# A change to a kernel

A Trainium2 kernel in raw Bass. Each change is traced through the code before it is run; then its result is given, and at the end why.

## The inputs

From the reference program:

~~~python
kernel_name = 'mk_seq_preln_d4_jaxref_r8_a78c78'
~~~

The reference program's inputs, by name, type and shape:

~~~text
L0_attn_x: float32 [16, 256, 128]
L0_attn_Wq: float32 [128, 1024]
L0_attn_Wk: float32 [128, 1024]
L0_attn_Wv: float32 [128, 1024]
L0_attn_Wg: float32 [128, 1024]
L0_attn_Wo: float32 [1024, 128]
L0_attn_w1: float32 [128, 342]
L0_attn_w2: float32 [128, 342]
L0_attn_w3: float32 [342, 128]
L0_attn_g_attn: float32 [128]
L0_attn_g_ffn: float32 [128]
L0_ffn_weight: float32 [128, 128]
L0_ffn_bias: float32 [128]
L1_attn_Wq: float32 [128, 128]
L1_attn_bq: float32 [128]
L1_attn_Wk: float32 [128, 128]
L1_attn_bk: float32 [128]
L1_attn_Wv: float32 [128, 128]
L1_attn_bv: float32 [128]
L1_attn_Wo: float32 [128, 128]
L1_attn_bo: float32 [128]
L1_ffn_wg: float32 [128, 8]
L1_ffn_w1: float32 [8, 128, 512]
L1_ffn_b1: float32 [8, 512]
L1_ffn_w2: float32 [8, 512, 128]
L1_ffn_b2: float32 [8, 128]
L2_attn_Wq: float32 [128, 128]
L2_attn_Wk: float32 [128, 128]
L2_attn_Wv: float32 [128, 128]
L2_attn_Wo: float32 [128, 128]
L2_ffn_ln1_g: float32 [128]
L2_ffn_ln1_b: float32 [128]
L2_ffn_w1: float32 [512, 128]
L2_ffn_b1: float32 [512]
L2_ffn_ln2_g: float32 [512]
L2_ffn_ln2_b: float32 [512]
L2_ffn_w2: float32 [128, 512]
L2_ffn_b2: float32 [128]
L3_attn_ln_gamma: float32 [128]
L3_attn_ln_beta: float32 [128]
L3_attn_W_in: float32 [128, 512]
L3_attn_b_in: float32 [512]
L3_attn_conv_w: float32 [4, 256]
L3_attn_conv_b: float32 [256]
L3_attn_W_x: float32 [256, 96]
L3_attn_W_dt: float32 [64, 256]
L3_attn_b_dt: float32 [256]
L3_attn_A_log: float32 [256, 16]
L3_attn_D: float32 [256]
L3_attn_W_out: float32 [256, 128]
L3_attn_b_out: float32 [128]
L3_ffn_router_w: float32 [128, 8]
L3_ffn_router_b: float32 [8]
L3_ffn_w1: float32 [8, 128, 512]
L3_ffn_b1: float32 [8, 512]
L3_ffn_w2: float32 [8, 512, 128]
L3_ffn_b2: float32 [8, 128]
L3_ffn_ln_g: float32 [128]
L3_ffn_ln_b: float32 [128]
~~~

## The kernel

This version passes the check below. Parts that the changes do not touch are left out, as marked.

~~~python
from contextlib import ExitStack
import concourse.bass as bass
import numpy as np
from concourse import mybir
F32 = mybir.dt.float32
BF16 = mybir.dt.bfloat16
I32 = mybir.dt.int32
ALU = mybir.AluOpType
ACT = mybir.ActivationFunctionType
AXX = mybir.AxisListType.X
ds = bass.ds
P = 128
# ... lines 13 to 20 left out
def wait_apart(eng, g, sem, value):
# ... lines 22 to 24 left out
    if eng is g.pool:
# ... lines 26 to 51 left out
def constants():
# ... lines 53 to 62 left out
    after, upto = np.where(u > t, 1.0, 0.0), np.where(u <= t, 1.0, 0.0)
# ... lines 64 to 68 left out
    freq = np.exp(np.arange(0, 8, 2, dtype=np.float32) * np.float32(-np.log(10000.0) / 8))
# ... lines 70 to 88 left out
def halves(ap):
    return ap.rearrange("p (a b) -> p a b", a=2)
def load(nc, g):
# ... lines 92 to 98 left out
    with nc.Block() as block:
        @block.sync
        def _(sp):
            for dst, src in g.first:
# ... lines 103 to 113 left out
        def _(dve):
            dve.wait_ge(g.loaded, 16 * len(g.first))
# ... lines 116 to 122 left out
class Norm:
# ... lines 124 to 130 left out
    def vector(self, dve):
# ... lines 132 to 135 left out
        if self.eps2 is None:
# ... lines 137 to 145 left out
    def gpsimd(self, pool):
# ... lines 147 to 149 left out
        if self.eps2 is not None:
# ... lines 151 to 157 left out
class Finish:
# ... lines 159 to 163 left out
    def vector(self, dve, u, i, s, x_ready):
        g = self.g
        wait_apart(dve, g, x_ready, i + 1)
# ... lines 167 to 175 left out
def gla(nc, g):
# ... lines 177 to 207 left out
    def first(s):
        return isinstance(s, int) and s == 0
# ... lines 210 to 213 left out
    ORDER = [item for step in range(HP) for item in PLAN[step] if item]
# ... lines 215 to 220 left out
    def bank_free(s, item):
# ... lines 222 to 226 left out
        before = ORDER[i]
        if before == "y":
            return y_ready, s - 1
        if before == "r":
            return rqT_ready, s + 1
        kind, c = before[0], int(before[1:] or 0)
        return {"h": (h_ready, s + 1), "z": (z_ready, s * 4 + (c + 1)), "k": (ksq_ready, s * 4 + (c + 1)),
                "q": (qsq_ready, s * 4 + (c + 1)), "v": (v_ready, s * 4 + (c + 1))}[kind]
    def pe_item(pe, s, k, item):
# ... lines 236 to 238 left out
        if not (first(s) and ORDER.index(item) < 2):
            sem, value = bank_free(s, item)
            pe.wait_ge(sem, value)
        kind, c = item[0], int(item[1:] or 0)
        if kind == "h":
# ... lines 244 to 247 left out
        elif kind == "y":
            pe_result(pe, s - 2)
        elif kind == "r":
# ... lines 251 to 254 left out
        else:
            if item == "z0":
                pe.wait_ge(h_ready, s + 1)
            w = {"z": g.Wg, "k": g.Wk, "q": g.Wq, "v": g.Wv}[kind]
            psum = {"z": z_psum, "k": k_psum, "q": q_psum, "v": v_psum}[kind]
# ... lines 260 to 271 left out
    def act_item(act, s, k, item):
# ... lines 273 to 275 left out
        kind, c = item[0], int(item[1:] or 0)
        if kind == "h":
            act.wait_ge(h_psum, s + 1)
            act.activation(hT[k][:, :], PB[:, 0:256], ACT.Copy).then_inc(h_ready, 1)
        if kind == "z":
            act.wait_ge(z_ready, s * 4 + (c + 1))
            act.activation(chunk_out(az, c), chunk_out(az, c), ACT.Exp, scale=-1.0).then_inc(ze_ready, 1)
        if kind == "k" or kind == "q":
            psum, done, summed = (k_psum, ksq_ready, kss_ready) if kind == "k" else (q_psum, qsq_ready, qss_ready)
# ... lines 285 to 287 left out
            elif kind == "q":
# ... lines 289 to 293 left out
        if kind == "r":
            act.wait_ge(r_psum, s + 1)
            act.activation(rqT[k][0:32, :], PB[0:32, 0:256], ACT.Copy).then_inc(rqT_ready, 1)
    def dve_item(dve, s, k, item):
# ... lines 298 to 300 left out
        kind, c = item[0], int(item[1:] or 0)
        if kind == "z":
# ... lines 303 to 307 left out
        if kind == "k" or kind == "q":
            done, summed = (ksq_ready, kss_ready) if kind == "k" else (qsq_ready, qss_ready)
            dve.wait_ge(done, s * 4 + (c + 1))
            dve.tensor_reduce(ss[:, int(kind == "k"), c // 2, (c % 2) * 8:(c % 2 + 1) * 8],
                              sq[:, :].rearrange("p (h d) -> p h d", d=DK), AXX, ALU.add).then_inc(summed, 1)
        if kind == "v":
# ... lines 314 to 320 left out
        if kind == "y":
# ... lines 322 to 331 left out
    def pe_project(pe, s, k, hp):
        ch = slice(hp * P, (hp + 1) * P)
        if hp >= 1 or not first(s):
# ... lines 335 to 339 left out
        if hp >= 1 or not first(s):
# ... lines 341 to 344 left out
    def pe_scores(pe, s, hp):
        b = hp % 2
        pe.wait_ge(qkx_ready, at(s, hp))
        if hp >= 1 or not first(s):
            pe.wait_ge(sc_ready, at(s, hp - 1))
            pe.wait_ge(cr_ready, at(s, hp - 1))
        for t in range(2):
            pe.matmul(SC[t][:, 0:256], km[b][:, t, :], qm[b][:, t, :, :].rearrange("p h t -> p (h t)"),
                      start=True, stop=True)
        for t in range(2):
            pe.matmul(halves(SC[t][0:64, 0:256])[:, :, 64:P], k64[b][:, t, :],
                      q64[b][:, t, :, :], start=True, stop=True)
        pe.matmul(SC[0][:, 256:512], k128[b][:, :], q128[b][:, :, :].rearrange("p h t -> p (h t)"),
                  start=True, stop=True).then_inc(s_psum, 1)
    def pe_context(pe, s, k, hp):
# ... lines 360 to 365 left out
        if hp >= 1 or not first(s):
# ... lines 367 to 381 left out
    def act_exponentials(act, s, hp):
        b = hp % 2
        act.wait_ge(e_psum, at(s, hp))
        if hp >= 2 or not first(s):
# ... lines 386 to 390 left out
    def act_cross(act, s, hp):
        act.wait_ge(sc_ready, at(s, hp))
        act.activation(s0[hp % 2][:, :, P:2 * P], halves(SC[0][:, 256:512]), ACT.Copy).then_inc(cr_ready, 1)
    def dve_factors(dve, s, hp):
# ... lines 395 to 397 left out
        q, kk, e = halves(QK[:, 0:256]), halves(QK[:, 256:512]), ex[b]
# ... lines 399 to 406 left out
    def dve_seen(dve, s, hp):
        b = hp % 2
        wait_apart(dve, g, s_psum, at(s, hp))
        seen = halves(g.seen[:, :])
        dve.copy_predicated(s1[b][:, :, :], seen, halves(SC[1][:, 0:256]))
        dve.copy_predicated(s0[b][:, :, 0:P], seen, halves(SC[0][:, 0:256])).then_inc(sc_ready, 1)
# ... lines 413 to 418 left out
        for step in range(HP):
# ... lines 420 to 426 left out
    def whole(project, one_back, two_back, item, tokens=None):
        def body(eng, s, k, nxt):
            last = isinstance(nxt, int) and nxt == NSEQ
            for step in range(HP):
                plan = [("y" if x == "y" else "") if last else x for x in PLAN[step]]
                project(eng, s, k, step)
                item(eng, nxt, 1 - k, plan[0])
                if step == 0 and tokens and not last:
                    tokens(eng, nxt)
                if step >= 1 or not first(s):
                    one_back(eng, *((s, k, step - 1) if step >= 1 else (s - 1, 1 - k, HP - 1)))
                item(eng, nxt, 1 - k, plan[1])
                if step >= 2 or not first(s):
                    two_back(eng, *((s, k, step - 2) if step >= 2 else (s - 1, 1 - k, HP + step - 2)))
                item(eng, nxt, 1 - k, plan[2])
# ... lines 442 to 460 left out
    with nc.Block() as block:
# ... lines 462 to 483 left out
        def _(pool):
# ... lines 485 to 491 left out
            def scales(s):
                for j, out, summed, bounded, done in ((1, rnk[:, :, :], kss_ready, kmax_ready, rnk_ready),
# ... lines 494 to 497 left out
                    pool.tensor_tensor(out, ss[:, j, :, :], halves(g.neg_half[:, 0:2 * HEADS]), ALU.pow)\
# ... lines 499 to 510 left out
        def _(pe):
            pe.wait_ge(prep, 4)
            pe.wait_ge(zeroed, 3)
            turns(pe, start_of(pe_item),
                  whole(pe_project, lambda e, s, k, hp: pe_scores(e, s, hp), pe_context, pe_item),
                  end_of(lambda e, s, k, hp: pe_scores(e, s, hp), pe_context, pe_result))
    sb.close()
    sig.close()
def swiglu(nc, g):
# ... lines 520 to 534 left out
    hT_psum, hT_ready, ab_psum, e_ready, e1_ready, sig_ready, as_ready, m_ready, o_psum, z_ready, x_ready = (
# ... lines 536 to 541 left out
    with nc.Block() as block:
# ... lines 543 to 548 left out
        def _(dve):
            for w in (g.w1, g.w2):
                dve.tensor_scalar(w[:, :], w[:, :], g.g_ffn[:, 0:1], None, ALU.mult).then_inc(prep, 1)
            with dve.Fori(0, NSEQ // 2) as i:
# ... lines 553 to 576 left out
                for u in U:
                    dve.wait_ge(sig_ready[u], i + 1)
                    dve.tensor_tensor(m[u][:, 0:2, :], e[u][:, 0:2, :], halves(A[u][0:FW, :]), ALU.mult)
                    dve.tensor_tensor(m[u][:, 2, :], e[u][:, 2, :], B[u][0:FW, 0:256], ALU.mult)\
                        .then_inc(as_ready[u], 1)
                for u in U:
                    dve.wait_ge(as_ready[u], i + 1)
                    dve.tensor_tensor(m[u][:, 0:2, :], m[u][:, 0:2, :], halves(C[u][0:FW, :]), ALU.mult)
                    dve.tensor_tensor(m[u][:, 2, :], m[u][:, 2, :], B[u][0:FW, 256:512], ALU.mult)\
                        .then_inc(m_ready[u], 1)
                for u in U:
# ... lines 588 to 592 left out
                    dve.tensor_tensor(g.x[:, seq_cols(s)], z[u][:, :], g.x[:, seq_cols(s)], ALU.add)\
                        .then_inc(x_ready[u], 1)
                for u in U:
                    fin.vector(dve, u, i, i * 2 + u, x_ready[u])
# ... lines 597 to 604 left out
        def _(act):
            with act.Fori(0, NSEQ // 2) as i:
# ... lines 607 to 609 left out
                for u in U:
                    act.wait_ge(ab_psum[u], i + 1)
                    act.activation(e[u][:, 0:2, :], halves(A[u][0:FW, :]), ACT.Exp, scale=-1.0)
# ... lines 613 to 645 left out
    def __init__(self, eng, sems, i, per, items=(0, 1)):
        self.eng, self.sems, self.i, self.per, self.n, self.items = eng, sems, i, per, 0, items
    def step(self, f, apart=None):
# ... lines 649 to 664 left out
def mx_quantise(chain, x, y, amax, sc, z, r, t, n):
# ... lines 666 to 671 left out
    chain.step(lambda u: dve.tensor_reduce(amax[u][:, :], blocks(x[u]), AXX, ALU.max, apply_absolute_value=True))
# ... lines 673 to 698 left out
def mx_linear(nc, g):
    sb, sig = Space(nc, "mx"), Signals(nc, "mx")
# ... lines 701 to 713 left out
    steps, xd_ready, xT_psum, xT_ready, o_psum, x_ready = (
# ... lines 715 to 717 left out
    with nc.Block() as block:
        @block.vector
        def _(dve):
# ... lines 721 to 728 left out
            with dve.Fori(0, NSEQ // 2) as i:
# ... lines 730 to 733 left out
                for u in U:
                    s = i * 2 + u
                    dve.wait_ge(o_psum[u], i + 1)
                    dve.tensor_tensor(g.x[:, seq_cols(s)], O[u][:, 0:256], g.x[:, seq_cols(s)], ALU.add)\
                        .then_inc(x_ready[u], 1)
                for u in U:
                    fin.vector(dve, u, i, i * 2 + u, x_ready[u])
# ... lines 741 to 769 left out
def causal_attention(nc, g):
# ... lines 771 to 782 left out
    mx = [sb(f"mx{u}", [P, 2]) for u in U]
# ... lines 784 to 789 left out
    names = ["xn", "xTp", "xT", "qkp", "vp", "qk", "v", "sp", "sm", "mx", "nmx", "p", "rinv", "pTp", "pT", "cp",
             "cT", "op", "z", "x"]
    (xn_ready, xT_psum, xT_ready, qk_psum, v_psum, qk_ready, v_ready, s_psum, sm_ready, mx_ready, nmx_ready,
     p_ready, rinv_ready, pT_psum, pT_ready, c_psum, cT_ready, o_psum, z_ready, x_ready) = [sig(n, 2) for n in names]
    B = [[g.pb[4 * u + j] for j in range(4)] for u in U]
    with nc.Block() as block:
        @block.vector
        def _(dve):
            norm.vector(dve)
            dve.tensor_scalar(bqs[:, :], g.l1_bq[:, :], QS, None, ALU.mult).then_inc(prep, 1)
            with dve.Fori(0, NSEQ // 2) as i:
# ... lines 801 to 809 left out
                for u in U:
                    dve.wait_ge(sm_ready[u], i + 1)
                    dve.tensor_reduce(mx[u][:, 0:1], sm[u][:, 0:P], AXX, ALU.max)
                    dve.tensor_reduce(mx[u][:, 1:2], sm[u][:, P:3 * P], AXX, ALU.max).then_inc(mx_ready[u], 1)
                for u in U:
                    dve.wait_ge(mx_ready[u], i + 1)
                    dve.tensor_scalar(mx[u][:, :], mx[u][:, :], -1.0, None, ALU.mult).then_inc(nmx_ready[u], 1)
# ... lines 817 to 822 left out
                for u in U:
# ... lines 824 to 833 left out
                    dve.tensor_tensor(g.x[:, seq_cols(s)], z[u][:, :], g.x[:, seq_cols(s)], ALU.add)\
                        .then_inc(x_ready[u], 1)
                for u in U:
                    fin.vector(dve, u, i, i * 2 + u, x_ready[u])
# ... lines 838 to 841 left out
        def _(act):
            act.wait_ge(prep, 1)
            with act.Fori(0, NSEQ // 2) as i:
# ... lines 845 to 852 left out
                for u in U:
                    act.wait_ge(nmx_ready[u], i + 1)
                    act.activation(sm[u][:, 0:P], sm[u][:, 0:P], ACT.Exp, bias=mx[u][:, 0:1],
                                   accum_out=sums[u][:, 0:1])
                    act.activation(sm[u][:, P:3 * P], sm[u][:, P:3 * P], ACT.Exp, bias=mx[u][:, 1:2],
# ... lines 858 to 910 left out
def router(nc, g, name, w, bias, by_weight):
# ... lines 912 to 924 left out
    done, exp_ready, oh_ready, cum_psum, cum_ready = sig("done"), sig("exp"), sig("oh"), sig("cump"), sig("cum")
# ... lines 926 to 939 left out
    with nc.Block() as block:
        @block.vector
        def _(dve):
# ... lines 943 to 960 left out
            step(dve.tensor_reduce(m[:, :], lg3, AXX, ALU.max))
            step(dve.tensor_tensor(pr[:, :, :], lg3, per_tile(m), ALU.subtract))
            dve.wait_ge(exp_ready, 1)
            step(dve.tensor_reduce(s1[:, :], pr[:, :, :], AXX, ALU.add))
            step(dve.reciprocal(s1[:, :], s1[:, :]))
            step(dve.tensor_tensor(pr[:, :, :], pr[:, :, :], per_tile(s1), ALU.mult))
            for oh, top in ((oh1, p1), (oh2, p2)):
                step(dve.tensor_reduce(top[:, :], pr[:, :, :], AXX, ALU.max))
                step(dve.tensor_tensor(tmp[:, :, :], pr[:, :, :], per_tile(top), ALU.is_equal))
                step(dve.tensor_tensor(tmp[:, :, :], tmp[:, :, :], per_expert(g.expert_order[:, :]), ALU.mult))
                step(dve.tensor_reduce(m[:, :], tmp[:, :, :], AXX, ALU.max))
                step(dve.tensor_tensor(oh[:, :, :], tmp[:, :, :], per_tile(m), ALU.is_equal))
                if oh is oh1:
# ... lines 974 to 979 left out
            if by_weight:
# ... lines 981 to 988 left out
                with dve.Fori(0, BITS) as b:
# ... lines 990 to 996 left out
                    with nc.allow_low_precision(reason="counts up to 32 are exact in bf16"):
                        dve.tensor_reduce(hits[:, :], hit[:, :, :].rearrange("p t e -> p e t"), AXX, ALU.add)\
# ... lines 999 to 1062 left out
        def _(pe):
            with pe.Fori(0, NSEQ // 2) as i:
# ... lines 1065 to 1069 left out
                for u in U:
                    pe.wait_ge(xT_ready[u], i + 1)
                    for h in range(2):
                        o = L[u][:, h * E_N:(h + 1) * E_N]
                        ins = pe.matmul(o, xT[u][:, h * P:(h + 1) * P], w[:, :], start=True, stop=bias is None)
                        if bias is not None:
# ... lines 1076 to 1091 left out
def experts(nc, g, name, w1, b1, w2, b2, last):
# ... lines 1093 to 1106 left out
    y_psum, sum_ready, x_ready, st_ready, mv_ready, ve_ready, rs_ready, ln_ready = (
# ... lines 1108 to 1111 left out
    with nc.Block() as block:
# ... lines 1113 to 1166 left out
        def _(dve):
            dve.memset(free[:, :], 0.0).then_inc(y_free, 2)
            with dve.Fori(0, NGROUP) as i:
# ... lines 1170 to 1183 left out
                        else:
                            ins = dve.tensor_scalar(acc[:, t, :], y, coef, None, ALU.mult)
                    ins.then_inc(sum_ready, 1)
                    dve.wait_ge(sum_ready, at(i, e))
                    dve.memset(free[:, :], 0.0).then_inc(y_free, 1)
                dve.wait_ge(b_psum, i + 1)
                dve.tensor_tensor(flat, BB[:, :], flat, ALU.add).then_inc(acc_ready, 1)
                wait_apart(dve, g, acc_ready, i + 1)
                for t in range(GT):
                    ins = dve.bn_stats(st[:, t, :], acc[:, t, :])
                ins.then_inc(st_ready, 1)
                wait_apart(dve, g, st_ready, i + 1)
                for t in range(GT):
                    ins = dve.bn_aggr(mv[:, t, :], st[:, t, :])
                ins.then_inc(mv_ready, 1)
                dve.wait_ge(mv_ready, i + 1)
                if not last:
                    dve.tensor_copy(g.mv[:, ds(i * (GT * 2), GT * 2)], mv[:, :, :].rearrange("p t k -> p (t k)"))
                    dve.tensor_copy(g.x[:, cols], flat).then_inc(x_ready, 1)
                    dve.wait_ge(x_ready, i + 1)
                else:
                    dve.tensor_scalar(ve[:, :], mv[:, :, 1], LN_EPS, None, ALU.add).then_inc(ve_ready, 1)
                    dve.wait_ge(rs_ready, i + 1)
                    for t in range(GT):
                        ins = dve.tensor_scalar(acc[:, t, :], acc[:, t, :], mv[:, t, 0:1], rs[:, t:t + 1],
                                                ALU.subtract, ALU.mult)
                    ins.then_inc(ln_ready, 1)
                    dve.wait_ge(ln_ready, i * 4 + 1)
                    dve.tensor_tensor(acc[:, :, :], acc[:, :, :],
                                      g.l3_ln_g[:, :].unsqueeze(1).broadcast_to([P, GT, P]), ALU.mult)\
                        .then_inc(ln_ready, 1)
                    dve.wait_ge(ln_ready, i * 4 + 2)
                    dve.tensor_tensor(acc[:, :, :], acc[:, :, :],
                                      g.l3_ln_b[:, :].unsqueeze(1).broadcast_to([P, GT, P]), ALU.add)\
                        .then_inc(ln_ready, 1)
                    dve.wait_ge(ln_ready, i * 4 + 3)
                    dve.tensor_tensor(g.x[:, cols], flat, g.x[:, cols], ALU.add).then_inc(ln_ready, 1)
                    dve.wait_ge(ln_ready, i * 4 + 4)
    sb.close()
    sig.close()
def router1(nc, g):
    router(nc, g, "r1", g.r1_w, None, False)
def experts1(nc, g):
    experts(nc, g, "e1", g.e1_w1, g.e1_b1, g.e1_w2, g.e1_b2, False)
def router3(nc, g):
    router(nc, g, "r3", g.r3_w, g.r3_b, True)
def experts3(nc, g):
    experts(nc, g, "e3", g.e3_w1, g.e3_b1, g.e3_w2, g.e3_b2, True)
RH, HD = 16, 8
RP = RH // 2
Q_PARTS, K_PARTS = (0, 0, 1, 0, 2, 1), (0, 1, 0, 2, 0, 1)
def rope_attention(nc, g):
    sb, sig = Space(nc, "ra"), Signals(nc, "ra")
    norm = Norm(g, sb, sig)
    fin = Finish(g, sb, sig, 1)
    SC = float(HD) ** -0.5
    R = range(2)
    base, sel = sb("base", [P, 6, P]), sb("sel", [P, 6, RP, P], BF16)
    max_of, identb = sb("max_of", [P, RP], BF16), sb("identb", [P, P], BF16)
    xn, xT = sb("xn", [P, 2, P]), sb("xT", [P, SEQ])
    qk = sb("qk", [P, 2 * SEQ])
    parts = [sb(f"part{j}", [P, 2 * SEQ], BF16) for j in range(3)]
    kk = [sb(f"k{k}", [P, RP, SEQ], BF16) for k in R]
    qz = [sb(f"q{k}", [P, RP, 2 * SEQ], BF16) for k in R]
    v = [sb(f"v{k}", [P, 2, RH, 32]) for k in R]
    mx, mrest = sb("mx", [P, 2, 2, RP]), sb("mrest", [P, 2, 2, RP])
    mb = sb("mb", [P, 2, 2, 32], BF16)
    neg = sb("neg", [P, 2 * SEQ], BF16)
    pT = [sb(f"pT{b}", [P, 2 * SEQ]) for b in range(4)]
    cs = sb("cs", [P, 4, SEQ])
    rinv = sb("rinv", [P, 2, RH])
    cn, cT = sb("cn", [P, 2, P]), sb("cT", [P, SEQ])
    CT, SB, PR = g.pb[0:2], g.pb[2:4], g.pb[4:8]
    loads, zeroed, built = sig("loads"), sig("zeroed"), sig("built")
    names = ["xn", "xTp", "xT", "qkp", "vp", "v", "rope", "hi", "rest", "mid", "low", "kp", "qp", "kc", "qc", "mp",
             "mx", "mh", "mr", "mm", "ml", "mTp", "neg", "sp", "p", "cp", "c0", "c1", "cTp", "rinv", "cn", "cnTp",
             "cnT", "op", "x"]
    (xn_ready, xT_psum, xT_ready, qk_psum, v_psum, v_ready, rope_ready, hi_ready, rest_ready, mid_ready, low_ready,
     k_psum, q_psum, k_ready, q_ready, m_psum, mx_ready, mh_ready, mrest_ready, mm_ready, ml_ready, mT_psum,
     neg_ready, s_psum, p_ready, c_psum, cs0_ready, cs1_ready, ct_psum, rinv_ready, cn_ready, cnT_psum, cnT_ready,
# ... lines 1264 to 1269 stand in the diff
        if step == 1:
            dve.wait_ge(qk_psum, s + 1)
            if not first(s):
                dve.wait_ge(low_ready, s)
# ... lines 1274 to 1287 stand in the diff
            dve.wait_ge(mh_ready, s + 1)
            for t in range(2):
                ins = dve.scalar_tensor_tensor(out=mrest[:, t, :, :], in0=mx[:, t, :, :], scalar=-1.0,
                                               in1=mb[:, t, :, 0:8], op0=ALU.mult, op1=ALU.subtract)
            ins.then_inc(mrest_ready, 1)
            dve.wait_ge(mrest_ready, s + 1)
            dve.tensor_copy(mb[:, :, :, 8:16], mrest[:, :, :, :]).then_inc(mm_ready, 1)
            dve.wait_ge(mm_ready, s + 1)
            dve.tensor_tensor(mb[:, :, :, 16:24], mrest[:, :, :, :], mb[:, :, :, 8:16], ALU.subtract)\
                .then_inc(ml_ready, 1)
    def pool_prepare(pool, s):
        wait_apart(pool, g, rope_ready, s + 1)
        pool.tensor_copy(parts[0][:, :], qk[:, :]).then_inc(hi_ready, 1)
        pool.wait_ge(hi_ready, s + 1)
        pool.tensor_tensor(qk[:, :], qk[:, :], parts[0][:, :], ALU.subtract).then_inc(rest_ready, 1)
        wait_apart(pool, g, rest_ready, s + 1)
        pool.tensor_copy(parts[1][:, :], qk[:, :]).then_inc(mid_ready, 1)
        pool.wait_ge(mid_ready, s + 1)
        pool.tensor_tensor(parts[2][:, :], qk[:, :], parts[1][:, :], ALU.subtract).then_inc(low_ready, 1)
    def act_prepare(act, s, k, step):
        if step == 0:
            act.wait_ge(xT_psum, s + 1)
            act.activation(xT[:, :], PR[0][:, 0:256], ACT.Copy).then_inc(xT_ready, 1)
        if step == 1:
# ... lines 1312 to 1319 stand in the diff
                ins = act.activation(qz[k][rows, 2 * b:2 * b + 2, a * 256:(a + 1) * 256], halves(PR[1][rows, :]),
                                     ACT.Copy)
            ins.then_inc(q_ready, 1)
        if step == 7:
            act.wait_ge(mT_psum, s + 1)
            for a in range(2):
                ins = act.activation(neg[32 * a:32 * a + 32, a * 256:(a + 1) * 256],
                                     PR[0][32 * a:32 * a + 32, 0:256], ACT.Copy)
            ins.then_inc(neg_ready, 1)
    def pe_maxima(pe, s, k, h):
        if h >= 2:
            pe.wait_ge(mx_ready, s * RH + (h - 1))
        for t in range(2):
            c = (h % 2) * 256 + t * P
# ... lines 1334 to 1342 stand in the diff
        if step == 1:
            pe.wait_ge(xT_ready, s + 1)
            for j, w in enumerate((g.l2_Wq, g.l2_Wk)):
                ins = pe.matmul(PR[1][:, j * 256:(j + 1) * 256], w[:, :], xT[:, :], start=True, stop=True)
            ins.then_inc(qk_psum, 1)
            for h in range(2):
# ... lines 1349 to 1356 stand in the diff
            for side, (bank, done, psum) in enumerate(((PR[1], q_ready, q_psum), (PR[0], k_ready, k_psum))):
                if b:
                    pe.wait_ge(done, s * 4 + b)
                for c in range(2):
                    for j in range(3):
                        ins = pe.matmul(bank[:, c * 256:(c + 1) * 256], sel[:, 3 * side + j, 2 * b + c, :],
                                        parts[j][:, side * 256:(side + 1) * 256], start=(j == 0), stop=(j == 2))
                ins.then_inc(psum, 1)
        if step == 7:
            pe.wait_ge(ml_ready, s + 1)
            for t in range(2):
                ins = pe.matmul(PR[0][0:64, t * P:(t + 1) * P], mb[:, t, :, :].rearrange("p a r -> p (a r)"),
                                identb[:, :], start=True, stop=True)
            ins.then_inc(mT_psum, 1)
    def pe_scores(pe, s, k, p):
        if p == 0:
            pe.wait_ge(neg_ready, s + 1)
        for t in range(2):
            if p or not first(s):
                pe.wait_ge(p_ready, s * RH + (2 * p + t - 1))
            pe.matmul(SB[t][:, :], kk[k][:, p, t * P:(t + 1) * P], qz[k][:, p, :], start=True, stop=False)
            pe.matmul(SB[t][:, :], max_of[:, p:p + 1].broadcast_to([P, P]), neg[:, :], start=False, stop=True)\
                .then_inc(s_psum, 1)
    def pe_context(pe, s, k, p, a):
        h = 2 * p + a
        if a == 0:
            pe.wait_ge(p_ready, s * RH + (2 * p + 2))
        rows = slice(32 * (h % 4), 32 * (h % 4) + 32)
        c = (h // 4 % 2) * 256
        for t in range(2):
            ins = pe.matmul(CT[h // 8][rows, c:c + 256], v[k][:, t, h, :],
                            pT[2 * (p % 2) + t][:, a * 256:(a + 1) * 256], start=(t == 0), stop=(t == 1))
        if a:
            ins.then_inc(c_psum, 1)
    def act_exp(act, s, p):
        for t in range(2):
            act.wait_ge(s_psum, s * RH + (2 * p + t + 1))
            if t == 0 and (p >= 2 or not first(s)):
                act.wait_ge(c_psum, s * RP + (p - 1))
            act.activation(pT[2 * (p % 2) + t][:, :], SB[t][:, :], ACT.Exp, scale=SC).then_inc(p_ready, 1)
    def pe_finish(pe, s, step):
        if step == 1:
            pe.wait_ge(cs0_ready, s + 1)
            pe.wait_ge(cs1_ready, s + 1)
            for t in range(2):
                for a in range(4):
                    ins = pe.transpose(PR[2 + t][:, a * P:(a + 1) * P], cs[:, a, t * P:(t + 1) * P], g.ident[:, :])
            ins.then_inc(ct_psum, 1)
        if step == 2:
            pe.wait_ge(cn_ready, s + 1)
            for t in range(2):
                ins = pe.transpose(PR[2][:, t * P:(t + 1) * P], cn[:, t, :], g.ident[:, :])
            ins.then_inc(cnT_psum, 1)
        if step == 3:
            pe.wait_ge(cnT_ready, s + 1)
            for t in range(2):
                ins = pe.matmul(PR[3][:, t * P:(t + 1) * P], cT[:, t * P:(t + 1) * P], g.l2_Wo[:, :],
                                start=True, stop=True)
            ins.then_inc(o_psum, 1)
    def act_finish(act, s, step):
        if step == 0:
            act.wait_ge(c_psum, s * RP + RP)
            act.activation(cs[:, 0:2, :], halves(CT[0][:, :]), ACT.Copy).then_inc(cs0_ready, 1)
        if step == 2:
            act.wait_ge(cnT_psum, s + 1)
            act.activation(cT[:, :], PR[2][:, 0:256], ACT.Copy).then_inc(cnT_ready, 1)
    def dve_finish(dve, s, step):
        if step == 0:
            dve.wait_ge(c_psum, s * RP + RP)
            dve.tensor_copy(cs[:, 2:4, :], halves(CT[1][:, :])).then_inc(cs1_ready, 1)
        if step == 1:
            dve.wait_ge(ct_psum, s + 1)
            views = [PR[2 + t][:, :].rearrange("p (h d) -> p h d", h=RH) for t in range(2)]
            for t in range(2):
                ins = dve.reciprocal(rinv[:, t, :], views[t][:, :, HD])
            ins.then_inc(rinv_ready, 1)
            dve.wait_ge(rinv_ready, s + 1)
            for t in range(2):
                ins = dve.tensor_tensor(cn[:, t, :].rearrange("p (h d) -> p h d", h=RH), views[t][:, :, 0:HD],
                                        rinv[:, t, :].unsqueeze(2).broadcast_to([P, RH, HD]), ALU.mult)
            ins.then_inc(cn_ready, 1)
        if step == 3:
            dve.wait_ge(o_psum, s + 1)
            dve.tensor_tensor(g.x[:, seq_cols(s)], PR[3][:, 0:256], g.x[:, seq_cols(s)], ALU.add)\
                .then_inc(x_ready, 1)
            fin.vector(dve, 0, s, s, x_ready)
    def turns(eng, start, body, end):
        start(eng)
        body(eng, 0, 0, 1)
        with eng.Fori(0, NSEQ // 2 - 1) as i:
            body(eng, i * 2 + 1, 1, i * 2 + 2)
# ... lines 1448 to 1480 stand in the diff
            for a in range(2):
                if step:
# ... lines 1483 to 1494 stand in the diff
        for step in range(4):
            pe_finish(pe, NSEQ - 1, step)
# ... lines 1497 to 1507 stand in the diff
            for step in range(8):
                prepare(eng, 0, 0, step)
        return start
    def side_end(finish):
        def end(eng):
            for step in range(4):
                finish(eng, NSEQ - 1, step)
        return end
    with nc.Block() as block:
        @block.sync
        def _(sp):
            sp.dma_start(base[:, :, :], g.part_rows).then_inc(loads, 16)
            sp.wait_ge(loads, 16)
            for dst, src in g.expert_loads:
                sp.dma_start(dst, src).then_inc(loads, 16)
            sp.wait_ge(loads, 16 * (len(g.expert_loads) + 1))
        @block.vector
        def _(dve):
            for k in R:
                dve.memset(v[k][:, :, :, HD:32], 1.0)
            dve.memset(neg[:, :], 0.0)
            dve.memset(mb[:, :, :, :], 0.0).then_inc(zeroed, 1)
            dve.tensor_copy(max_of[:, :], g.max_rows[:, :])
            dve.tensor_copy(identb[:, :], g.ident[:, :])
            norm.vector(dve)
            dve.wait_ge(loads, 16)
            for j in range(6):
                ins = dve.tensor_tensor(sel[:, j, :, :], base[:, j, :].unsqueeze(1).broadcast_to([P, RP, P]),
                                        g.pair_rows[:, :].unsqueeze(2).broadcast_to([P, RP, P]), ALU.mult)
            ins.then_inc(built, 1)
            dve.wait_ge(zeroed, 1)
            turns(dve, side_start(dve_prepare), side_body(lambda e, s, p: None, dve_finish, dve_prepare),
                  side_end(dve_finish))
        @block.gpsimd
        def _(pool):
            for k in R:
                ins = pool.memset(qz[k][:, :, :], 0.0)
            ins.then_inc(zeroed, 1)
            norm.gpsimd(pool)
            with pool.Fori(0, NSEQ) as s:
                pool_prepare(pool, s)
        @block.scalar
        def _(act):
            act.wait_ge(zeroed, 2)
            turns(act, side_start(act_prepare), side_body(act_exp, act_finish, act_prepare), side_end(act_finish))
        @block.tensor
        def _(pe):
            pe.wait_ge(zeroed, 2)
            pe.wait_ge(built, 1)
            turns(pe, pe_start, pe_body, pe_end)
    sb.close()
    sig.close()
def ternary_mlp(nc, g):
    sb, sig = Space(nc, "tm"), Signals(nc, "tm")
    U = range(2)
    norm = Norm(g, sb, sig, eps2=1e-5)
    fin = Finish(g, sb, sig)
    C4 = HID // P
    W2 = P + 1
    part = sb("part", [P, 2])
    scale = sb("scale", [P, 2])
    unit = sb("unit", [P, 2])
    wr = sb("wr", [P, HID])
    w1g = sb("w1g", [P, HID])
    w2g = sb("w2g", [P, C4, W2])
    shift = sb("shift", [P, C4, P])
    b1 = sb("b1", [P, C4])
    wsum, b2 = sb("wsum", [P, P]), sb("b2", [P, P])
    xn = [sb(f"xn{u}", [P, 2, P]) for u in U]
    xT = [sb(f"xT{u}", [P, SEQ]) for u in U]
    a = [sb(f"a{u}", [P, C4, SEQ]) for u in U]
    a2 = [sb(f"a2{u}", [P, C4, SEQ]) for u in U]
    nm = [sb(f"nm{u}", [P, 2]) for u in U]
    m2 = [sb(f"m2{u}", [P, 2]) for u in U]
    r = [sb(f"r{u}", [P, 2]) for u in U]
    z = [sb(f"z{u}", [P, 2, P]) for u in U]
    prep, sum_psum, w_ready, fold_psum = sig("prep"), sig("sump"), sig("w"), sig("foldp")
    names = ["xn", "xTp", "xT", "hp", "a", "a2", "op", "nm", "m2", "ve", "r", "z", "z2", "x"]
    (xn_ready, xT_psum, xT_ready, h_psum, a_ready, a2_ready, o_psum, nm_ready, m2_ready, ve_ready, r_ready,
     z_ready, z2_ready, x_ready) = [sig(n, 2) for n in names]
    B = [[g.pb[4 * u + j] for j in range(4)] for u in U]
    with nc.Block() as block:
        @block.vector
        def _(dve):
# ... lines 1592 to 1598 left out
            dve.tensor_reduce(part[:, 0:1], w1, AXX, ALU.add, apply_absolute_value=True)
            step(dve.tensor_reduce(part[:, 1:2], w2, AXX, ALU.add, apply_absolute_value=True))
# ... lines 1601 to 1619 left out
            with dve.Fori(0, NSEQ // 2) as i:
# ... lines 1621 to 1637 left out
                for u in U:
# ... lines 1639 to 1646 left out
                    dve.tensor_tensor(g.x[:, seq_cols(s)], z[u][:, :, :].rearrange("p a d -> p (a d)"),
                                      g.x[:, seq_cols(s)], ALU.add).then_inc(x_ready[u], 1)
                for u in U:
                    fin.vector(dve, u, i, i * 2 + u, x_ready[u])
# ... lines 1651 to 1714 left out
def mamba(nc, g):
# ... lines 1716 to 1749 left out
    (xn_ready, xT_psum, xT_ready, ur_psum, ub_ready, cv_ready, e_ready, e1_ready, rc_ready, uc_ready, xd_psum,
     xd_ready, d_psum, z_ready, az_ready, ez_ready, lz_ready, dl_ready, du_ready, dA_ready, bc_psum, dbu_ready,
     hs_ready, hc_ready, y_psum, yy_ready, o_psum, xz_ready, x_ready, st_ready, mv_ready, mvs_ready,
# ... lines 1753 to 1833 left out
    def pe_prepare(pe, s, k, stage):
        if stage == 0:
            pe.wait_ge(xn_ready, s + 1)
            for h in range(2):
                ins = pe.transpose(TB[:, h * P:(h + 1) * P], xn[:, h, :], g.ident[:, :])
            ins.then_inc(xT_psum, 1)
        if stage == 1:
            pe.wait_ge(xT_ready, s + 1)
            for c in range(4):
                ins = pe.matmul((UB, RB)[c // 2][:, (c % 2) * 256:(c % 2 + 1) * 256], win[:, c * P:(c + 1) * P],
                                xT[:, :], start=True, stop=True)
            ins.then_inc(ur_psum, 1)
        if stage == 4:
            pe.wait_ge(uc_ready, s + 1)
            for j, w in enumerate((W_dx, W_bc)):
                for c in range(ND):
                    ins = pe.matmul(TB[:, j * 256:(j + 1) * 256], w[:, c, :], uc[k][:, c, :], start=(c == 0),
                                    stop=(c == ND - 1))
            ins.then_inc(xd_psum, 1)
        if stage == 5:
            pe.wait_ge(xd_ready, s + 1)
            for c in range(ND):
                ins = pe.matmul(UB[:, c * 256:(c + 1) * 256], W_dt[:, c * P:(c + 1) * P], xd[:, :],
                                start=True, stop=True)
            ins.then_inc(d_psum, 1)
# ... lines 1859 to 1890 left out
    def dve_residual(dve, s, k):
# ... lines 1892 to 1895 left out
        dve.tensor_tensor(g.x[:, seq_cols(s)], x0f, g.x[:, seq_cols(s)], ALU.add).then_inc(x_ready, 1)
        wait_apart(dve, g, x_ready, s + 1)
# ... lines 1898 to 1949 left out
    def dve_body(dve, s, k, nxt):
        for grp in range(NG):
# ... lines 1952 to 1957 left out
            if nxt is not None and grp in DVE_WHEN:
                dve_prepare(dve, nxt, 1 - k, DVE_WHEN[grp])
        if nxt is not None:
            dve.wait_ge(du_ready, nxt + 1)
            dve_multiply(dve, nxt, 1 - k, 0)
# ... lines 1963 to 1972 left out
    def act_body(act, s, k, nxt):
        for grp in range(NG - 1):
# ... lines 1975 to 1977 left out
            if nxt is not None and grp in ACT_WHEN:
                act_prepare(act, nxt, 1 - k, ACT_WHEN[grp])
        if nxt is not None:
            act.wait_ge(hs_ready, s * NG + (NG - 1))
            act_first(act, nxt, 1 - k)
    def pe_start(pe):
        for stage in range(STAGES):
            pe_prepare(pe, 0, 0, stage)
# ... lines 1986 to 1988 left out
    def pe_body(pe, s, k, nxt):
        for grp in range(NG):
            if nxt is not None and grp == (NS - 4) // SG:
                pe.wait_ge(bc_ready, nxt + 1)
            for n in (grp * SG, grp * SG + 1):
# ... lines 1994 to 1996 left out
                elif nxt is not None:
                    pe_broadcast(pe, nxt, 1 - k, n + 4 - NS)
            if nxt is not None and grp in PE_WHEN:
                pe_prepare(pe, nxt, 1 - k, PE_WHEN[grp])
# ... lines 2001 to 2056 left out
def program(nc, ins, consts, out):
    g = Globals()
    ctx = ExitStack()
    with ctx:
        def sb(name, shape, dt=F32):
            return ctx.enter_context(nc.sbuf_tensor(name, shape, dt))
        g.pb = [ctx.enter_context(nc.psum_tensor(f"bank{b}", [P, 512], F32)) for b in range(8)]
# ... lines 2064 to 2100 left out
        g.first, g.loads = g.loads, []
# ... lines 2102 to 2165 left out
def kernel(**inputs):
# ... lines 2167 to 2170 left out
    for name, a in laid_out(inputs).items():
        a = np.ascontiguousarray(a)
        arrays[f"in_{name}"] = a
        ins[name] = nc.dram_tensor(f"in_{name}", a.shape, mybir.dt.from_np(a.dtype), kind="ExternalInput").ap()
    for name, a in constants().items():
        arrays[f"const_{name}"] = a
        consts[name] = nc.dram_tensor(f"const_{name}", a.shape, mybir.dt.from_np(a.dtype), kind="ExternalInput").ap()
    out = nc.dram_tensor("out", (NSEQ, SEQ, P), F32, kind="ExternalOutput").ap()
# ... lines 2179 to 2181 left out
~~~

## The check

Each version is built for the chip and then run in the instruction-level simulator with its race detector on. The run must end, and the outputs must be finite and agree with the reference within bounds. A version can fail by a data race, a semaphore race, a deadlock, NaN or inf, wrong values, a read of memory that it has not written, or a refusal by the build. The simulator fills memory that was never written with NaN and refuses most reads of bytes that still belong to an earlier tile.

## Change 1, to the kernel above

~~~diff
--- before.py
+++ after.py
@@ -1264,6 +1264,9 @@
      o_psum, x_ready) = [sig(n) for n in names]
     def first(s):
         return isinstance(s, int) and s == 0
+    def maxima_at(step):
+        before = [4 * (step - 4) + 2, 4 * (step - 4) + 3] if 4 <= step < 8 else []
+        return before + ([4 * (step - 3), 4 * (step - 3) + 1] if 3 <= step < 7 else [])
     def dve_prepare(dve, s, k, step):
         if step == 0:
             normalised(dve, g, xn, s, g.rs).then_inc(xn_ready, 1)
@@ -1274,14 +1277,13 @@
             dve.tensor_tensor(halves(qk[:, :]), halves(PR[1][:, :]),
                               g.rope[:, :].unsqueeze(1).broadcast_to([P, 2, SEQ]), ALU.mult).then_inc(rope_ready, 1)
         if 3 <= step < 7:
-            for h in range(4 * (step - 3), 4 * (step - 3) + 4):
-                dve.wait_ge(m_psum, s * RH + (h + 1))
-                dve.tensor_reduce(mx[:, :, h % 2, h // 2], halves(PR[2 + h % 2][:, :]), AXX, ALU.max)\
-                    .then_inc(mx_ready, 1)
-        if 2 <= step < 6:
-            b = step - 2
+            b = step - 3
             dve.wait_ge(k_psum, s * 4 + (b + 1))
             dve.tensor_copy(kk[k][:, 2 * b:2 * b + 2, :], halves(PR[0][:, :])).then_inc(k_ready, 1)
+        for h in maxima_at(step):
+            dve.wait_ge(m_psum, s * RH + (h + 1))
+            dve.tensor_reduce(mx[:, :, h % 2, h // 2], halves(PR[2 + h % 2][:, :]), AXX, ALU.max)\
+                .then_inc(mx_ready, 1)
         if step == 7:
             dve.wait_ge(mx_ready, s * RH + RH)
             dve.tensor_scalar(mb[:, :, :, 0:8], mx[:, :, :, :], -1.0, None, ALU.mult).then_inc(mh_ready, 1)
@@ -1312,8 +1314,8 @@
             act.wait_ge(v_psum, s + 1)
             act.activation(v[k][:, :, :, 0:HD], PR[0][:, 256:512].rearrange("p (a h d) -> p a h d", a=2, h=RH),
                            ACT.Copy).then_inc(v_ready, 1)
-        if 2 <= step < 6:
-            b = step - 2
+        if 3 <= step < 7:
+            b = step - 3
             act.wait_ge(q_psum, s * 4 + (b + 1))
             for a in range(2):
                 rows = slice(64 * a, 64 * a + 64)
@@ -1334,9 +1336,13 @@
             ins = pe.matmul(PR[2 + h % 2][:, t * 256:(t + 1) * 256], qz[k][:, h // 2, c:c + P], kk[k][:, h // 2, :],
                             start=True, stop=True)
         ins.then_inc(m_psum, 1)
-    def pe_prepare(pe, s, k, step):
+    def pe_prepare(pe, s, k, step, kind):
+        if (kind == 3) != (3 <= step < 7):
+            return
         if step == 0:
             pe.wait_ge(xn_ready, s + 1)
+            if not first(s):
+                pe.wait_ge(neg_ready, s)
             for h in range(2):
                 ins = pe.transpose(PR[0][:, h * P:(h + 1) * P], xn[:, h, :], g.ident[:, :])
             ins.then_inc(xT_psum, 1)
@@ -1349,8 +1355,8 @@
                 ins = pe.matmul(PR[0][:, 256 + h * P:256 + (h + 1) * P], xT[:, h * P:(h + 1) * P], g.l2_Wv[:, :],
                                 start=True, stop=True)
             ins.then_inc(v_psum, 1)
-        if 2 <= step < 6:
-            b = step - 2
+        if 3 <= step < 7:
+            b = step - 3
             if b == 0:
                 pe.wait_ge(low_ready, s + 1)
                 pe.wait_ge(v_ready, s + 1)
@@ -1448,33 +1454,26 @@
             body(eng, i * 2 + 2, 0, i * 2 + 3)
         body(eng, NSEQ - 1, 1, None)
         end(eng)
-    def pe_maxima_of(pe, s, k, step, which):
-        if 3 <= step < 7:
-            if step == 3 and which[0] == 0 and not first(s):
-                pe.wait_ge(x_ready, s - 1)
-            for j in which:
-                pe_maxima(pe, s, k, 4 * (step - 3) + j)
     def pe_start(pe):
         for step in range(8):
+            pe_prepare(pe, 0, 0, step, 3)
             if 3 <= step < 7:
                 pe.wait_ge(q_ready, step - 2)
                 pe.wait_ge(k_ready, step - 2)
-            pe_maxima_of(pe, 0, 0, step, (0, 1, 2, 3))
-            pe_prepare(pe, 0, 0, step)
+            for h in maxima_at(step):
+                pe_maxima(pe, 0, 0, h)
+            pe_prepare(pe, 0, 0, step, 7)
     def pe_body(pe, s, k, nxt):
         for step in range(RP):
-            if not first(s):
-                if step == 3:
-                    pe_finish(pe, s - 1, 3)
-            pe_scores(pe, s, k, step)
-            front = nxt is not None and 3 <= step < 7
-            if front:
-                pe.wait_ge(q_ready, nxt * 4 + (step - 2))
-                pe.wait_ge(k_ready, nxt * 4 + (step - 2))
-                if step == 3 and not first(s):
-                    pe.wait_ge(x_ready, s)
-                pe_maxima(pe, nxt, 1 - k, 4 * (step - 3))
-                pe_maxima(pe, nxt, 1 - k, 4 * (step - 3) + 1)
+            if not first(s) and step == 3:
+                pe_finish(pe, s - 1, 3)
+            if nxt is not None and 3 <= step < 7:
+                pe_prepare(pe, nxt, 1 - k, step, 3)
+            if step:
+                pe_scores(pe, s, k, step)
+            if nxt is not None and 4 <= step < 8:
+                for j in (2, 3):
+                    pe_maxima(pe, nxt, 1 - k, 4 * (step - 4) + j)
             if step == 1 and not first(s):
                 pe.wait_ge(cs0_ready, s)
                 pe.wait_ge(cs1_ready, s)
@@ -1483,12 +1482,19 @@
                     pe_context(pe, s, k, step - 1, a)
                 elif not first(s):
                     pe_context(pe, s - 1, 1 - k, RP - 1, a)
-                if front:
-                    pe_maxima(pe, nxt, 1 - k, 4 * (step - 3) + 2 + a)
+                if nxt is not None and 3 <= step < 7:
+                    if a == 0:
+                        pe.wait_ge(q_ready, nxt * 4 + (step - 2))
+                        pe.wait_ge(k_ready, nxt * 4 + (step - 2))
+                        if step == 3 and not first(s):
+                            pe.wait_ge(x_ready, s)
+                    pe_maxima(pe, nxt, 1 - k, 4 * (step - 3) + a)
             if not first(s) and step < 3:
                 pe_finish(pe, s - 1, step)
-            if nxt is not None:
-                pe_prepare(pe, nxt, 1 - k, step)
+            if nxt is not None and not 3 <= step < 7:
+                pe_prepare(pe, nxt, 1 - k, step, step)
+            if step == 0:
+                pe_scores(pe, s, k, 0)
     def pe_end(pe):
         for a in range(2):
             pe_context(pe, NSEQ - 1, 1, RP - 1, a)
@@ -1497,11 +1503,14 @@
     def side_body(exp, finish, prepare):
         def body(eng, s, k, nxt):
             for step in range(RP):
-                exp(eng, s, step)
+                if step and not 3 <= step < 7:
+                    exp(eng, s, step)
                 if not first(s):
                     finish(eng, s - 1, step)
                 if nxt is not None:
                     prepare(eng, nxt, 1 - k, step)
+                if step == 0 or 3 <= step < 7:
+                    exp(eng, s, step)
         return body
     def side_start(prepare):
         def start(eng):
~~~

### Trace

1. Hunks in order.
- `maxima_at(step)` is new: step 3 gives [0,1], 4 gives [2,3,4,5], 5 gives [6..9], 6 gives [10..13], 7 gives [14,15].
- `dve_prepare`: the k copy out of PR[0] moves from steps 2..5 to 3..6, ahead of the maxima, which read PR[2] and PR[3].
- `act_prepare`: the q copies out of PR[1] move to steps 3..6.
- `pe_prepare`: it gains `kind` and a `neg_ready` wait at step 0; the q/k matmuls move to 3..6.
- `pe_start` and `pe_body`: q/k matmuls come before scores, maxima 2 and 3 of each group one step later, and scores 0 last in step 0. `pe_maxima_of` goes.
- `side_body`: `exp` runs after `prepare` at steps 0 and 3..6, before it at 1, 2 and 7.

2. Does the `kind` filter drop or repeat a step? `(kind == 3) != (3 <= step < 7)` returns. In `pe_start`, kind 3 runs only steps 3..6 and kind 7 only 0, 1, 2, 7. In the body, `not 3 <= step < 7` passes kind = step, which is 0, 1, 2 or 7 and never 3. Each step runs once.

3. Maxima operands. Head h reads pair h//2, and group b supplies pairs 2b and 2b+1, so heads 4b..4b+3. Heads 0 and 1 follow `q_ready`/`k_ready` = nxt*4+1 at step 3. Heads 2 and 3 at step 4 use pair 1 of that same group. Heads 4 and 5 follow the wait for nxt*4+2. Heads 14 and 15 at step 7 use pair 7, group 3, waited for at step 6. The copies of group 1 write pairs 2 and 3 while heads 2 and 3 read pair 1: disjoint. All 16 heads appear once, in the same order on PE and DVE, so the `m_psum` and `mx_ready` counts match.

4. Start by hand. PE step 3 waits `low_ready` 1 and `v_ready` 1, writes PR[1] and PR[0], then waits `q_ready` 1 and `k_ready` 1 and does heads 0, 1. DVE copies k, then reduces 0, 1. PE step 4 waits `done` at 1, issues group 1, then waits for 2; head 2 needs `mx_ready` 1, head 5 needs 4. DVE copies k group 1 before heads 2..5, and PE issued that group before those heads. Step 7 does heads 14, 15 and then waits `ml_ready`, which DVE raises after reducing them. No cycle arises.

5. Scores 0 used to wait for `neg_ready` before PR[0] was overwritten. Is the bank still protected? For nxt, PE now runs `pe.wait_ge(neg_ready, s)` with s = nxt. In the first body that is 1, raised by ACT in its start; in the body of s it is s+1, raised in the preceding step 7. That is exactly the last ACT read of PR[0]. The k copies ended earlier, by the `k_ready` wait of step 6. The transposes into PR[0] are ordered.

6. The other uses of the PR banks.
- Step 1: `xT_ready` precedes V into PR[0], and step 6's `q_ready` wait precedes qk into PR[1].
- Step 3, b = 0: `low_ready` implies that DVE's rope read of PR[1] ended, and `v_ready` frees PR[0].
- b = 1..3: `pe.wait_ge(done, s * 4 + b)` guards each bank.
- Step 7: mT follows the wait for `k_ready` nxt*4+4.

PSUM collisions go by bank and quadrant, as the Trainium skill's PSUM page says, and every pair here has a semaphore.

7. PR[2] and PR[3]. At step 3, `pe_finish(.., 3)` waits `cnT_ready`, which frees PR[2], and writes PR[3]. Before head 0, PE waits `x_ready` s, meaning DVE's residual of s-1 has read PR[3]. For s = 0 there is no finish, and the `ml_ready` wait of the start covers the old maxima. Heads 14 and 15 now end in step 7, but the same `ml_ready` wait comes before the next body's `pe_finish` step 1. The removed `x_ready, s - 1` wait in `pe_maxima_of` was reached only with s = 0, where `first(s)` skips it.

8. Can ACT and PE wait on each other in a body? Step 0: PE issues context 7 of s-1 (`p_ready` s*16, already raised), transposes, scores 0. ACT does finish 0 (`c_psum` s*8), the xT copy, then exp 0: the same order. Step 1: scores 1 needs `p_ready` s*16+1 from exp 0; context 0 needs +2; ACT takes exp 1, then the V copy. Step 2: scores 2 needs +3; ACT runs exp 2 before `cnT_psum`, which PE issues after context 1 (+4).

9. Step 3: PE does finish 3, q/k group 0, scores 3 (+5, exp 2), the a = 0 half of context 2 (+6), then waits for `q_ready`. ACT copies q, then exp 3. DVE takes `o_psum`, the residual, the k copy, head 0: PE issued everything it needs. Step 4: group 1 needs the copies of step 3; scores 4 need +7, from exp 3 at the end of ACT's step 3; heads 2 and 3 need `mx_ready` nxt*16+1 and +2, from DVE's step 3. Context 3 needs +8. Steps 5 and 6 repeat this.

10. Step 7: scores 7 needs +13 from exp 6; heads 14, 15; context 6 needs +14; then mT. ACT runs exp 7 first, whose `c_psum` s*8+6 was reached at context 5 in step 6. Then it writes `neg`. Does that overwrite `neg` under scores 7? `act.wait_ge(s_psum, s * RH + (2 * p + t + 1))` at p = 7, t = 1 demands s*16+16, so the last score matmul has completed.

11. SBUF reuse. kk and qz of 1-k were last read by scores of s-1, and the new writes wait on `k_psum`/`q_psum` of step 3, later PE instructions. MATMULs complete in program order, the Trainium skill's TensorE page says, so these increments cover earlier reads. v of 1-k is rewritten after `v_psum` of step 1, issued after context 7 of s-1. `parts` are overwritten after `rope_ready`, behind a later `qk_psum`. pT keeps its c_psum wait for pair p-2, and SB[t] its `p_ready` count 2p+t-1.

12. Last body, nxt None: only contexts, scores and finishes run. Scores 0 waits `neg_ready` NSEQ, raised by the preceding step 7; steps 3..6 run exp alone. `pe_end` then finds `p_ready` at its full count. No operand's shape, dtype or engine changed.

13. No fault follows from the printed lines. The riskiest new access is the step 0 transpose into PR[0] ahead of scores 0, closed by `pe.wait_ge(neg_ready, s)`; next is the interleaving of q/k groups with deferred maxima, whose counts close. The forecast is that the version passes.

Verdict before the run: it passes the check (chance of passing: 94 in 100).

### Result

The version passed the check.

## Why change 1 passed

A near version failed with a data race:

~~~text
PsumBankConflict: PSUM bank conflict (core 0): PE WRITE(bank4) and the earlier Activation READ(bank4) both use PSUM bank 4, partitions 0-31, and nothing orders them: the earlier instruction is Activation instruction #1364 and engine PE is only synchronized with Activation instructions through #1363.
Prior Instruction I-5513 : ACT Activation wait:S[ra_mTp]>=1 out=[dt.bfloat16@ra_neg_set:[[512, 32], [1, 256]]] in=[dt.float32@bank4_set:[[512, 32], [1, 256]], 0, 1, 0] func=ActivationFunctionType.Copy 
[cut]
~~~

From that version to this one:

~~~diff
--- before.py
+++ after.py
@@ -1342,4 +1342,6 @@
         if step == 0:
             pe.wait_ge(xn_ready, s + 1)
+            if not first(s):
+                pe.wait_ge(neg_ready, s)
             for h in range(2):
                 ins = pe.transpose(PR[0][:, h * P:(h + 1) * P], xn[:, h, :], g.ident[:, :])
~~~

The most fragile point is `PR[0]` (bank 4, since `PR` is `g.pb[4:8]`) at the turn from one sequence to the next. In preparation step 7, ACT reads it with two copies into `neg`, ending in `.then_inc(neg_ready, 1)`. The next PE writes there are the step 0 transposes.

In the old order, `pe_scores(pe, s, k, 0)` came first, and its `pe.wait_ge(neg_ready, s + 1)` also covered the bank. This change issues scores 0 after the transposes. The added `pe.wait_ge(neg_ready, s)`, called with `nxt`, asks for the same count: 1 in the first body, s+1 in body s.

The near version lacks only those two lines. Its message shows an ACT Copy from bank 4 to `ra_neg`, waiting on `ra_mTp` >= 1, unordered with a PE write to bank 4. The count 1 means sequence 0, so the write is likely the first body's transpose; the PE instruction is cut off.

The rule comes from the message and the Trainium skill's PSUM page: two engines on one bank and quadrant need ordering. The `xn_ready` wait says nothing about ACT's read.

The other moved work keeps its guards: `done` at `s * 4 + b` for the banks, `q_ready`/`k_ready` before each group's maxima, and `x_ready` before head 0. Chip behaviour: not run.

The trace in hindsight. Step 5 decided it: the lost cover of scores 0, replaced by `neg_ready` at the same count. The near run confirms that this wait is needed.

Step 8 is false in "p_ready s*16, already raised". Before context 7 of s-1, PE has waited only for (s-1)*16+14, at context 6 and at the second matmul group of scores 7. Counts 15 and 16 come from exp 7, and context 7 itself waits for s*16. Exp 7 needs only scores 7, which PE issued earlier, and `c_psum` (s-1)*8+6, from context 5, so the no-deadlock finding stands. Step 12 makes the same slip in "finds `p_ready` at its full count": in the last body PE has waited only for (NSEQ-1)*16+14, and the context in `pe_end` itself waits for NSEQ*16, from exp 7.

The other counts recount correctly. The pass settles, for the simulator, the doubts about deadlock and about `PR[2]`/`PR[3]`. No step guessed at left-out lines.

To carry over. When a matmul group that carries a semaphore wait is moved behind another PSUM write on the same engine, check whether its wait also protected the bank of that write, and whether the write now has its own wait for the last reader.
